# A change to a kernel

A Trainium2 kernel in raw Bass. Each change is traced through the code before it is run; then its result is given, and at the end why.

## The inputs

From the reference program:

~~~python
kernel_name = 'mk_audio_tower_d1_tok_audfeat256_c0a4a2'
~~~

The reference program's inputs, by name, type and shape:

~~~text
x: float32 [128, 1000, 16]
L0_tok_W: float32 [256, 256]
L0_tok_b: float32 [256]
L0_tok_gamma: float32 [256]
L0_tok_beta: float32 [256]
L0_attn_Wq: float32 [256, 256]
L0_attn_bq: float32 [256]
L0_attn_Wk: float32 [256, 256]
L0_attn_bk: float32 [256]
L0_attn_Wv: float32 [256, 256]
L0_attn_bv: float32 [256]
L0_attn_scale: float32 [1]
L0_ffn_router_w1: float32 [256, 128]
L0_ffn_router_b1: float32 [128]
L0_ffn_router_w2: float32 [128, 6]
L0_ffn_router_b2: float32 [6]
L0_ffn_expert_w1: float32 [6, 256, 256]
L0_ffn_expert_b1: float32 [6, 256]
L0_ffn_expert_w2: float32 [6, 256, 256]
L0_ffn_expert_b2: float32 [6, 256]
L0_ffn_expert_w3: float32 [6, 256, 256]
L0_ffn_expert_b3: float32 [6, 256]
~~~

## The kernel

This version passes the check below. Parts that the changes do not touch are left out, as marked.

~~~python
from contextlib import ExitStack
import numpy as np
import concourse.bass as bass
from concourse import mybir
F32 = mybir.dt.float32
F32R = mybir.dt.float32r
BF16 = mybir.dt.bfloat16
I32 = mybir.dt.int32
U32 = mybir.dt.uint32
ALU = mybir.AluOpType
ACT = mybir.ActivationFunctionType
AX_X = mybir.AxisListType.X
P = 128
BATCH, SEQ, FEAT = 128, 1000, 16
PATCH, STRIDE = 16, 8
TOK = (SEQ - PATCH) // STRIDE + 1
ROWS_X = SEQ * FEAT // P
D = 256
DC = D // P
NE, TOPK = 6, 2
E8 = 8
EPS = 1e-5
GB = 4
G = BATCH // GB
GT = GB * TOK
NTOK = BATCH * TOK
DEPTH = 5
RING = 3
TILE = 512
TB = TILE // P
REGION = NTOK + TILE
NT = (NTOK * TOPK + NE * (TILE - 1)) // TILE
REC = D + E8 + 1
SLOTS = 4
AHEAD = 2
NCHUNK = NE * 3 * DC
assert NCHUNK == G + DEPTH - 1
SMALL = 2 * DC + D + E8
LN1_N, AV_N, TOPK_N, POS_N = 25, 14, 25, 4
ADDED = 16 * TB
def wait(eng, sem, value):
    if value <= 0:
        return
    eng.wait_ge(sem, value)
def wait_apart(eng, sem, value, passed):
    eng.wait_ge(sem, value)
    eng.sem_inc(passed, 1)
def audio_tower(nc, x, tok_w, tok_b, tok_gamma, tok_beta, wq, bq, wk, bk, wv, bv, scale,
                rw1, rb1, rw2, rb2, eweights, esmall, out):
    with ExitStack() as ctx:
        def sb(name, shape, dt=F32):
            return ctx.enter_context(nc.sbuf_tensor(name, shape, dt))
        def sem(name):
            return ctx.enter_context(nc.semaphore(name))
        banks = [ctx.enter_context(nc.psum_tensor(f"bank{i}", [P, 512], F32)) for i in range(8)]
        rows_dram = nc.dram_tensor("expert_rows", [NE * REGION + TILE, REC], F32, kind="Internal").ap()
        split_dram = nc.dram_tensor("split_weights", [NCHUNK, P, 2 * D], F32, kind="Internal").ap()
        ident = sb("ident", [P, P])
        before = sb("before", [P, P], BF16)
# ... lines 60 to 72 left out
        pad_rows = sb("pad_rows", [P, TB, REC])
        h = sb("h", [P, RING, GB, D])
        rec = sb("rec", [P, RING, GB, REC])
# ... lines 76 to 90 left out
        place = sb("place", [P, RING, GB + 1, E8])
# ... lines 92 to 102 left out
        t_ge, t_prod = sb("t_ge", [1, NT, E8]), sb("t_prod", [1, NT, E8])
        t_row, t_exp, t_load = sb("t_row", [1, NT]), sb("t_exp", [1, NT]), sb("t_load", [1, NT])
        pad_at = sb("pad_at", [1, E8], I32)
        row_tab, exp_tab, load_tab = (sb(n, [1, NT], I32) for n in ("row_tab", "exp_tab", "load_tab"))
        t_seq, t_half, t_new = sb("t_seq", [1, NT]), sb("t_half", [1, NT + 1]), sb("t_new", [1, NT])
        add_tab = sb("add_tab", [1, NT], I32)
        w_sb = [sb(f"w_sb{i}", [P, 3, DC, 2, D], F32R) for i in range(SLOTS)]
        small = sb("small", [P, SLOTS, SMALL])
        xg = sb("xg", [P, SLOTS, TB, REC])
        with ExitStack() as part_a:
            def sba(name, shape, dt=F32):
                return part_a.enter_context(nc.sbuf_tensor(name, shape, dt))
# ... lines 115 to 137 left out
        gcol = sb("gcol", [P, 2, TB])
        S = {n: sem(n) for n in (
            "tok_loaded", "const_loaded", "pool_const", "dve_const", "invs", "proj_high", "proj_low", "bias_zero",
            "w_high", "w_low", "dummy_cleared", "xT_high", "xT_low", "xn1T_low", "tok_ps", "ln1", "rstd1", "rstd2", "rstd3", "xn1_ready", "xn1T_ps", "xn1T_sb",
            "qk_ps", "qk_sb", "v_ps", "v_ready", "scores_ps", "score_max", "probs_ready", "pT_ps", "pT_sb",
            "av_ps", "av", "xn2_ready", "xn2T_ps", "xn2T_sb", "rh_ps", "rh_sb", "logits_ps", "topk", "gate_exp",
            "pos_ps", "pos", "table", "pads_written", "routed",
            "txT_ps", "tx_act", "tx_lo", "h1_ps", "h1_v", "h1_split", "h2_ps", "h2_v", "h2_split",
            "tail_kept", "y_ps", "y_dve", "y_gated", "dve_passed", "pool_passed", "sp_passed", "first_loaded")}
        x_loaded = [sem(f"x_loaded{i}") for i in range(RING)]
        h2_stored = [sem(f"h2_stored{i}") for i in range(RING)]
        scattered = [sem(f"scattered{i}") for i in range(RING)]
        raw_loaded = [sem(f"raw_loaded{i}") for i in range(RING)]
        w_stored = [sem(f"w_stored{i}") for i in range(RING)]
        rows_loaded = [sem(f"rows_loaded{i}") for i in range(SLOTS)]
        w_loaded = [sem(f"w_loaded{i}") for i in range(SLOTS)]
        y_added = [sem(f"y_added{i}") for i in range(2)]
        N_TOK = 16 * 3
        N_CONST = 16 * 14
        def uses(slot):
            return (G - slot + RING - 1) // RING
        def pipeline(step):
            def straight(it):
                def group_of(s):
                    g = it - s
                    return (g, g % RING, g // RING) if 0 <= g < G else None
                step(it, group_of)
            for it in range(G + DEPTH - 1):
                straight(it)
        def slot_of(it, group_of):
            return it % RING, it // RING
        def bank_read(eng, *uses):
            for s, g, count in uses:
                if 0 <= g < G:
                    eng.wait_ge(s, count)
                    return
        def landed(t, slot, rnd):
            return (rnd * (SLOTS // 2) + slot // 2 + 1) * ADDED if t >= 0 else 0
        def tiles(step):
            for t in range(NT + 1):
                step(t, t % SLOTS, t // SLOTS)
        block = ctx.enter_context(nc.Block())
        @block.sync
        def _(sp):
            def const(dst, src):
                sp.dma_start(dst, src).then_inc(S["const_loaded"], 16)
            def load_x(g, slot):
                wait(sp, S["xT_low"], g - RING + 1)
                sp.dma_start(x_in[:, slot, :], x[:, bass.ds(g * (GB * ROWS_X), GB * ROWS_X)]
                             ).then_inc(x_loaded[slot], 16)
            def load_chunk(n, slot, rnd):
                wait(sp, S["w_low"], n - RING + 1)
                sp.dma_start(raw_w[:, slot, :], eweights[bass.ds(n, 1), :, :].rearrange("o p n -> (o p) n")
                             ).then_inc(raw_loaded[slot], 16)
# ... lines 192 to 200 left out
            const(rb2_bc[:], rb2.to_broadcast([P, NE]))
            const(rb1_col[:], rb1)
            load_chunk(0, 0, 0)
            sp.wait_ge(S["pool_const"], 8)
            sp.dma_start(out[NTOK:NTOK + TILE, :].rearrange("(p j) n -> p j n", p=P),
                         pad_rows[:, :, 0:D]).then_inc(S["dummy_cleared"], 16)
            sp.dma_start(rows_dram[NE * REGION:NE * REGION + TILE, :].rearrange("(p j) n -> p (j n)", p=P),
                         pad_rows[:].rearrange("p j n -> p (j n)")).then_inc(S["dummy_cleared"], 16)
            def step(it, group_of):
                slot_it, rnd_it = slot_of(it, group_of)
                if it + 1 < G:
                    load_x(it + 1, (slot_it + 1) % RING)
                if it + 1 < NCHUNK:
                    load_chunk(it + 1, (slot_it + 1) % RING, rnd_it)
                sp.wait_ge(S["w_low"], it + 1)
                sp.wait_ge(S["w_high"], it + 1)
                sp.dma_start(split_dram[bass.ds(it, 1), :, :].rearrange("o p n -> (o p) n"),
                             half_w[:, slot_it, :, :].rearrange("p b n -> p (b n)").bitcast(F32)
                             ).then_inc(w_stored[slot_it], 16)
                if G - 1 <= it < G - 1 + AHEAD:
                    slot = it - (G - 1)
                    for i in range(RING):
                        sp.wait_ge(w_stored[i], 16 * (3 * DC // RING))
                    sp.dma_start(w_sb[slot][:].rearrange("p a c b n -> p (a c) (b n)").bitcast(F32),
                                 split_dram[0:3 * DC, :, :].rearrange("q p n -> p q n")).then_inc(S["first_loaded"], 16)
                    sp.dma_start(small[:, slot, :], esmall[0, :, :]).then_inc(S["first_loaded"], 16)
                if group_of(2):
                    g, slot, rnd = group_of(2)
                    sp.wait_ge(S["av"], g * AV_N + 1 + GB)
                    sp.dma_start(out[bass.ds(g * GT, GT), :].rearrange("(b p) n -> p b n", p=TOK),
                                 h[0:TOK, slot, :, :]).then_inc(h2_stored[slot], 16)
            pipeline(step)
            sp.wait_ge(S["table"], 1)
            for e in range(NE):
                at = sp.value_load(pad_at[0:1, e:e + 1], min_val=0, max_val=NE * REGION)
                sp.dma_start(rows_dram[bass.ds(at, TILE), :].rearrange("(p j) n -> p (j n)", p=P),
                             pad_rows[:].rearrange("p j n -> p (j n)")).then_inc(S["pads_written"], 16)
            sp.wait_ge(S["table"], 14)
            for i in range(RING):
                sp.wait_ge(w_stored[i], 16 * (NCHUNK // RING))
            def expert_of(t):
                return (sp.value_load(exp_tab[0:1, bass.ds(t, 1)], min_val=0, max_val=NE - 1),
                        sp.value_load(load_tab[0:1, bass.ds(t, 1)], min_val=0, max_val=1))
            def load_weights(slot, expert, fresh):
                sp.dma_start(w_sb[slot][:].rearrange("p a c b n -> p (a c) (b n)").bitcast(F32),
                             split_dram[bass.ds(expert * (3 * DC), 3 * DC), :, :].rearrange("q p n -> p q n"),
                             cond=fresh != 0).then_inc(w_loaded[slot], 16)
                sp.dma_start(small[:, slot, :], esmall[bass.ds(expert, 1), :, :].rearrange("o p n -> (o p) n"),
                             cond=fresh != 0).then_inc(w_loaded[slot], 16)
            def row_of(t):
                return sp.value_load(row_tab[0:1, bass.ds(t, 1)], min_val=0, max_val=NE * REGION)
            def load_rows(slot, row):
                sp.dma_start(xg[:, slot, :, :].rearrange("p j n -> p (j n)"),
                             rows_dram[bass.ds(row, TILE), :].rearrange("(p j) n -> p (j n)", p=P)
                             ).then_inc(rows_loaded[slot], 16)
            sp.wait_ge(S["first_loaded"], 32 * AHEAD)
            load_weights(0, *expert_of(0))
            first_rows = [row_of(t) for t in range(SLOTS)]
            first_experts = [expert_of(t) for t in range(1, SLOTS)]
            for i in range(RING):
                sp.wait_ge(h2_stored[i], 16 * uses(i))
                sp.wait_ge(scattered[i], 16 * GB * TOPK * uses(i))
            sp.wait_ge(S["dummy_cleared"], 32)
            sp.wait_ge(S["pads_written"], 16 * NE)
            sp.sem_inc(S["routed"], 1)
            load_rows(0, first_rows[0])
            for t in range(1, SLOTS):
                load_rows(t, first_rows[t])
                load_weights(t, *first_experts[t - 1])
            def load_tile(t, slot, rnd):
                if t < SLOTS or t >= NT:
                    return
                wait_apart(sp, S["txT_ps"], (t - SLOTS + 1) * 2, S["sp_passed"])
                wait_apart(sp, S["tail_kept"], (t - SLOTS + 1) * 2, S["sp_passed"])
                load_rows(slot, row_of(t))
                wait_apart(sp, S["y_dve"], (t - SLOTS + 1) * 4, S["sp_passed"])
                load_weights(slot, *expert_of(t))
            tiles(load_tile)
            for i in range(2):
                sp.wait_ge(y_added[i], (NT - i + 1) // 2 * ADDED)
        @block.gpsimd
        def _(pool):
            done = S["pool_const"]
            pool.memset(ident[:], 0.0).then_inc(done, 1)
            pool.memset(before[:], 0.0).then_inc(done, 1)
            pool.memset(ones[:], 1.0).then_inc(done, 1)
            pool.memset(pad_rows[:], 0.0).then_inc(done, 1)
            pool.wait_ge(done, 4)
            pool.affine_select(out=ident[:], in_=ident[:], compare_op=ALU.not_equal, fill=1.0, base=0,
                               pattern=[[-1, P]], channel_multiplier=1).then_inc(done, 1)
            pool.affine_select(out=before[:], in_=before[:], compare_op=ALU.is_ge, fill=1.0, base=0,
                               pattern=[[-1, P]], channel_multiplier=1).then_inc(done, 1)
# ... lines 293 to 312 left out
            def inverse_std(which, ready, g):
                pool.tensor_scalar(vareps[0:TOK, which, :], mv[0:TOK, which, :, 1], EPS, None,
                                   ALU.add).then_inc(ready, 1)
                pool.wait_ge(ready, g * 2 + 1)
                pool.tensor_tensor(rstd[0:TOK, which, :], vareps[0:TOK, which, :], neghalf[0:TOK, :],
                                   ALU.pow).then_inc(ready, 1)
            def scatter(slot, pieces):
                for n in pieces:
                    j, k = divmod(n, TOPK)
                    pool.indirect_dma_start(
                        rows_dram, bass.IndirectOffsetOnAxis(ap=row_i[0:TOK, slot, j, k:k + 1], axis=0),
                        rec[0:TOK, slot, j, :], None).then_inc(scattered[slot], 16)
            def step(it, group_of):
                x0, x2, x4, x5 = (group_of(s) for s in (0, 2, 4, 5))
                if x0:
                    g, slot, rnd = x0
                    wait_apart(pool, S["ln1"], g * LN1_N + 2 * GB, S["pool_passed"])
                    inverse_std(0, S["rstd1"], g)
                if x5:
                    scatter(x5[1], range(3, 6))
                if x0:
                    g, slot, rnd = x0
                    wait(pool, S["xn1_ready"], g * GB)
                    wait_apart(pool, S["ln1"], g * LN1_N + 6 * GB, S["pool_passed"])
                    inverse_std(1, S["rstd2"], g)
                if x5:
                    scatter(x5[1], range(6, 8))
                if x2:
                    g, slot, rnd = x2
                    wait(pool, S["xn2_ready"], g * GB)
                    wait_apart(pool, S["av"], g * AV_N + 1 + 3 * GB, S["pool_passed"])
                    inverse_std(2, S["rstd3"], g)
                if x4:
                    g, slot, rnd = x4
                    pool.wait_ge(S["pos"], (g + 1) * POS_N)
                    pool.wait_ge(S["topk"], (g + 1) * TOPK_N)
                    wait_apart(pool, S["xn2_ready"], (g + 1) * GB, S["pool_passed"])
                    scatter(slot, range(3 if g < G - 1 else GB * TOPK))
            pipeline(step)
            pool.wait_ge(S["routed"], 1)
            pool.wait_ge(S["table"], 15)
            def add_tile(t, slot, rnd):
                if t == 0:
                    return
                s = (slot - 1) % SLOTS
                ys = (slot - 1) % 2
                if t in (2, 3):
                    pool.wait_ge(y_added[1 - ys], ADDED)
                elif t > 3:
                    at = pool.value_load(add_tab[0:1, bass.ds(t - 1, 1)], min_val=ADDED, max_val=NT * ADDED)
                    pool.wait_ge(y_added[1 - ys], at)
                wait_apart(pool, S["y_gated"], t * TB, S["pool_passed"])
                for j in range(TB):
                    pool.indirect_dma_start(
                        out, bass.IndirectOffsetOnAxis(ap=tail[:, s, j, E8:].bitcast(I32), axis=0),
                        yo[:, ys, j, :], None, compute_op=ALU.add).then_inc(y_added[ys], 16)
            tiles(add_tile)
        @block.tensor
        def _(pe):
            pe.wait_ge(S["pool_const"], 19)
            def product(bank, lhs, rhs, first, last):
                for n, (a, b) in enumerate(((0, 0), (0, 1), (1, 0))):
                    mm = pe.matmul(bank, lhs[a], rhs[b], start=(first and n == 0), stop=(last and n == 2))
                return mm
            def step(it, group_of):
# ... lines 378 to 445 left out
                if x4:
# ... lines 447 to 450 left out
                    W = GB * E8
# ... lines 452 to 512 left out
            def turn(t, slot, rnd):
                pe.wait_ge(rows_loaded[slot], rnd * 16 + 16)
                for c in range(DC):
                    wait(pe, S["tx_act"], t * 4 - 3 + c)
                    for j in range(TB):
                        mm = pe.transpose(banks[c][:, j * P:(j + 1) * P], xg[:, slot, j, c * P:(c + 1) * P], ident[:])
                    mm.then_inc(S["txT_ps"], 1)
            def layer(slot, n, bank, hi, lo, read, count, done):
                w = w_sb[slot]
                for m in range(DC):
                    wait(pe, read, count + m)
                    for c in range(DC):
                        for p, (wh, act) in enumerate(((0, hi), (0, lo), (1, hi))):
                            mm = pe.matmul(banks[bank + m][:], w[:, n, c, wh, m * P:(m + 1) * P], act[:, c, :],
                                           start=(c == 0 and p == 0), stop=(c == DC - 1 and p == 2))
                    mm.then_inc(done, 1)
            def tile_step(t, slot, rnd):
                if t < NT:
                    pe.wait_ge(w_loaded[slot], rnd * 32 + 32)
                    pe.wait_ge(S["tx_lo"], t * 2 + 2)
                    pe.wait_ge(S["tx_act"], t * 4 + 4)
                    layer(slot, 0, 2, x_hi, x_lo, S["h1_v"], t * 2 - 1, S["h1_ps"])
                if t + 1 < NT:
                    nxt = (slot + 1) % SLOTS
                    turn(t + 1, nxt, rnd + (slot + 1) // SLOTS)
                if t >= 1:
                    w = w_sb[(slot - 1) % SLOTS]
                    pe.wait_ge(S["h2_split"], t * 4)
                    for b in range(2):
                        wait(pe, S["y_dve"], (t - 1) * 4 - 1 + b)
                        for j in (2 * b, 2 * b + 1):
                            for c in range(DC):
                                for p, (act, wh) in enumerate(((h2_hi, 0), (h2_lo, 0), (h2_hi, 1))):
                                    mm = pe.matmul(banks[6 + b][:, (j % 2) * D:(j % 2 + 1) * D],
                                                   act[:, c, j * P:(j + 1) * P], w[:, 2, c, wh, :],
                                                   start=(c == 0 and p == 0), stop=(c == DC - 1 and p == 2))
                        mm.then_inc(S["y_ps"], 1)
                if t < NT:
                    pe.wait_ge(S["h1_split"], t * 4 + 4)
                    layer(slot, 1, 4, h1_hi, h1_lo, S["h2_v"], t * 2 - 1, S["h2_ps"])
            turn(0, 0, 0)
            tiles(tile_step)
        @block.scalar
        def _(act):
            def const(dst, src):
                act.dma_start(dst, src).then_inc(S["const_loaded"], 16)
# ... lines 559 to 565 left out
            def high_halves(n):
                act.activation(proj[n][:, 0, :, :], proj_raw[n][:], ACT.Identity).then_inc(S["proj_high"], 1)
            def high_bias(n):
                for r in (0, 32):
                    act.activation(bias_row[n][r:r + 1, :], bias_raw[n][r:r + 1, :], ACT.Identity
                                   ).then_inc(S["proj_high"], 1)
            act.wait_ge(S["tok_loaded"], N_TOK)
            act.wait_ge(S["pool_const"], 19)
            high_halves("tok")
            high_bias("tok")
            def step(it, group_of):
# ... lines 577 to 663 left out
                                       banks[6 + pair][0:TOK, :].rearrange("p (b n) -> p b n", b=2),
                                       ACT.Identity).then_inc(S["v_ready"], 1)
            pipeline(step)
            def read_rows(t):
                for c in range(DC):
                    act.wait_ge(S["txT_ps"], t * 2 + c + 1)
                    if c == 0:
                        wait(act, S["tx_lo"], t * 2)
                    act.activation(xv[:, c, :], banks[c][:], ACT.Identity).then_inc(S["tx_act"], 1)
                for c in range(DC):
                    act.wait_ge(S["tx_act"], t * 4 + 1 + c)
                    act.activation(x_hi[:, c, :], xv[:, c, :], ACT.Identity).then_inc(S["tx_act"], 1)
            def tile_step(t, slot, rnd):
                if t < NT:
                    for m in range(DC):
                        if m == 0:
                            act.wait_ge(w_loaded[slot], rnd * 32 + 32)
                        act.wait_ge(S["h1_ps"], t * 2 + m + 1)
                        wait(act, S["h1_split"], t * 4 - 2 + 2 * m)
                        act.activation(h1v[:, m, :], banks[2 + m][:], ACT.Relu,
# ... lines 684 to 701 left out
        def _(v):
            def low_halves(n, high):
                v.wait_ge(S["proj_high"], high)
                v.tensor_tensor(proj[n][:, 1, :, :], proj_raw[n][:], proj[n][:, 0, :, :].bitcast(F32),
                                ALU.subtract).then_inc(S["proj_low"], 1)
            def low_bias(n, high):
                v.wait_ge(S["proj_high"], high)
                v.tensor_tensor(bias_row[n][32:33, :], bias_raw[n][32:33, :], bias_row[n][32:33, :].bitcast(F32),
                                ALU.subtract).then_inc(S["proj_low"], 1)
            v.wait_ge(S["tok_loaded"], N_TOK)
            v.wait_ge(S["pool_const"], 19)
            low_halves("tok", 1)
            low_bias("tok", 3)
            R = slice(0, TOK)
            def embedded(j):
                return banks[6 + j // 2][R, (j % 2) * D:(j % 2 + 1) * D]
# ... lines 718 to 727 left out
            def step(it, group_of):
# ... lines 729 to 765 left out
                if x4:
# ... lines 767 to 771 left out
                    v.tensor_tensor(place[R, slot, :, :],
                                    banks[4][R, 0:(GB + 1) * E8].rearrange("p (b e) -> p b e", e=E8),
                                    carry.unsqueeze(1).to_broadcast([TOK, GB + 1, E8]), ALU.add).then_inc(S["pos"], 1)
                if x0:
                    g, slot, rnd = x0
                    at = g * LN1_N
                    v.wait_ge(S["rstd1"], g * 2 + 2)
                    for j in range(GB):
                        v.scalar_tensor_tensor(out=y[R, j, :], in0=embedded(j), scalar=mv[R, 0, j, 0:1],
# ... lines 781 to 798 left out
                    v.tensor_reduce(rowf[R, :, :], placed[R, :, :, :], AX_X, ALU.add).then_inc(S["pos"], 1)
                    v.wait_ge(S["pos"], at + 3)
                    wait(v, scattered[slot], rnd * (16 * GB * TOPK))
                    v.tensor_copy(row_i[R, slot, :, :], rowf[R, :, :]).then_inc(S["pos"], 1)
# ... lines 803 to 828 left out
            def group(col):
                return col.unsqueeze(2).to_broadcast([TOK, GB, E8])
# ... lines 831 to 885 left out
            def made(ins):
                ins.then_inc(s, 1)
                n[0] += 1
                v.wait_ge(s, n[0])
# ... lines 890 to 901 left out
            made(v.tensor_reduce(t_row[:], t_prod[:, :, 0:NE], AX_X, ALU.add))
            made(v.scalar_tensor_tensor(out=t_row[:], in0=t_iota[:], scalar=float(TILE), in1=t_row[:],
                                        op0=ALU.mult, op1=ALU.add))
            made(v.tensor_scalar(row_tab[:], t_row[:], float(NE * REGION), None, ALU.min))
            made(v.tensor_reduce(t_exp[:], t_ge[:, :, 0:NE - 1], AX_X, ALU.add))
            v.tensor_copy(exp_tab[:], t_exp[:])
            v.tensor_scalar(t_load[:, 0:AHEAD], t_exp[:, 0:AHEAD], 0.0, None, ALU.not_equal)
            v.memset(t_load[:, AHEAD:SLOTS], 1.0)
            v.tensor_tensor(t_load[:, SLOTS:NT], t_exp[:, SLOTS:NT], t_exp[:, 0:NT - SLOTS], ALU.not_equal
                            ).then_inc(S["dve_const"], 1)
            v.wait_ge(S["dve_const"], 1)
            v.tensor_copy(load_tab[:], t_load[:]).then_inc(s, 1)
            v.tensor_tensor(t_seq[:], t_exp[:], t_ge[:, :, NE - 1], ALU.add).then_inc(S["dve_const"], 1)
            v.wait_ge(S["dve_const"], 2)
            v.tensor_tensor(t_new[:, 1:NT], t_seq[:, 1:NT], t_seq[:, 0:NT - 1], ALU.not_equal
                            ).then_inc(S["dve_const"], 1)
            v.wait_ge(S["dve_const"], 3)
            v.tensor_tensor(t_new[:, 1:NT], t_new[:, 1:NT], t_ge[:, 1:NT, NE - 1], ALU.max).then_inc(S["dve_const"], 1)
            v.wait_ge(S["dve_const"], 4)
            v.scalar_tensor_tensor(out=t_new[:, 1:NT], in0=t_new[:, 1:NT], scalar=float(ADDED), in1=t_half[:, 1:NT],
                                   op0=ALU.mult, op1=ALU.add).then_inc(S["dve_const"], 1)
            v.wait_ge(S["dve_const"], 5)
            v.tensor_copy(add_tab[:, 1:NT], t_new[:, 1:NT]).then_inc(S["table"], 1)
            def split_low(lo, val, hi, ready):
                v.tensor_tensor(lo, val, hi.bitcast(F32), ALU.subtract).then_inc(ready, 1)
# ... lines 927 to 929 left out
                v.tensor_copy(tail[:, slot, :, 0:E8], xg[:, slot, :, D:D + E8]).then_inc(S["tail_kept"], 1)
# ... lines 931 to 941 left out
            def tile_step(t, slot, rnd):
# ... lines 943 to 946 left out
                if t >= 1:
                    p, ys = (slot - 1) % SLOTS, (slot - 1) % 2
                    at = (t - 1) * 4
                    wait(v, S["y_gated"], (t - 2) * TB)
                    wait(v, y_added[ys], landed(t - 3, (slot - 3) % SLOTS, rnd - (1 if slot < 3 else 0)))
                    v.wait_ge(w_loaded[p], (rnd - (1 if p == SLOTS - 1 else 0)) * 32 + 32)
                    v.tensor_tensor(gsel[:], tail[:, p, :, 0:E8],
                                    small[:, p, 2 * DC + D:SMALL].unsqueeze(1).to_broadcast([P, TB, E8]),
                                    ALU.mult).then_inc(S["y_dve"], 1)
                    v.wait_ge(S["y_dve"], at + 1)
                    v.tensor_reduce(gcol[:, ys, :], gsel[:], AX_X, ALU.add).then_inc(S["y_dve"], 1)
# ... lines 958 to 967 left out
def kernel(**inputs):
# ... lines 969 to 971 left out
    def columns(v):
        return np.moveaxis(v.reshape(*v.shape[:-1], DC, P), -1, -2)
    onehot = np.broadcast_to(np.eye(NE, E8, dtype=np.float32)[:, None, :], (NE, P, E8))
    small = np.concatenate([columns(a["L0_ffn_expert_b1"]), columns(a["L0_ffn_expert_b2"]),
                            np.broadcast_to(a["L0_ffn_expert_b3"][:, None, :], (NE, P, D)), onehot], axis=2)
# ... lines 977 to 990 left out
    for name, v in arrays.items():
        v = np.ascontiguousarray(v)
        feeds[f"in_{name}"] = v
        args.append(nc.dram_tensor(f"in_{name}", v.shape, mybir.dt.from_np(v.dtype), kind="ExternalInput").ap())
    out = nc.dram_tensor("out", [NTOK + TILE, D], F32, kind="ExternalOutput").ap()
    audio_tower(nc, *args, out)
    r = run(nc, [feeds], core_ids=[0])
    return r.results[0]["out"][:NTOK].reshape(BATCH, TOK, D)
~~~

## The check

Each version is built for the chip and then run in the instruction-level simulator with its race detector on. The run must end, and the outputs must be finite and agree with the reference within bounds. A version can fail by a data race, a semaphore race, a deadlock, NaN or inf, wrong values, a read of memory that it has not written, or a refusal by the build. The simulator fills memory that was never written with NaN and refuses most reads of bytes that still belong to an earlier tile.

## Change 1, to the kernel above

~~~diff
--- before.py
+++ after.py
@@ -32,12 +32,21 @@
 NT = (NTOK * TOPK + NE * (TILE - 1)) // TILE
 REC = D + E8 + 1
 SLOTS = 4
+WSLOTS = 2
 AHEAD = 2
 NCHUNK = NE * 3 * DC
 assert NCHUNK == G + DEPTH - 1
 SMALL = 2 * DC + D + E8
 LN1_N, AV_N, TOPK_N, POS_N = 25, 14, 25, 4
 ADDED = 16 * TB
+SPARE = NT - NTOK * TOPK // TILE
+LAST = 3
+LAST_RING = (G - LAST) % RING
+SENT = 16 * GB * TOPK * len(range(LAST_RING, G - LAST, RING))
+ALL_SENT = SENT + 16 * GB * TOPK * LAST
+SPARED = 16 * (2 + SPARE)
+ALL_PADS = SPARED + 16 * NE
+ROWS_AT, EXPERTS_AT, ADDS_AT = 16, 18, 19
 def wait(eng, sem, value):
     if value <= 0:
         return
@@ -53,7 +62,7 @@
         def sem(name):
             return ctx.enter_context(nc.semaphore(name))
         banks = [ctx.enter_context(nc.psum_tensor(f"bank{i}", [P, 512], F32)) for i in range(8)]
-        rows_dram = nc.dram_tensor("expert_rows", [NE * REGION + TILE, REC], F32, kind="Internal").ap()
+        rows_dram = nc.dram_tensor("expert_rows", [NE * REGION + SPARE * TILE, REC], F32, kind="Internal").ap()
         split_dram = nc.dram_tensor("split_weights", [NCHUNK, P, 2 * D], F32, kind="Internal").ap()
         ident = sb("ident", [P, P])
         before = sb("before", [P, P], BF16)
@@ -104,9 +113,13 @@
         t_row, t_exp, t_load = sb("t_row", [1, NT]), sb("t_exp", [1, NT]), sb("t_load", [1, NT])
         pad_at = sb("pad_at", [1, E8], I32)
         row_tab, exp_tab, load_tab = (sb(n, [1, NT], I32) for n in ("row_tab", "exp_tab", "load_tab"))
+        t_wload, wload_tab = sb("t_wload", [1, NT]), sb("wload_tab", [1, NT], I32)
+        t_seen, t_more, t_room = sb("t_seen", [1, E8]), sb("t_more", [1, E8]), sb("t_room", [1, SLOTS, NE - 1])
+        t_left, t_need = sb("t_left", [1, SLOTS]), sb("t_need", [1, 2, SLOTS])
+        need_tab = sb("need_tab", [1, 2, SLOTS], I32)
         t_seq, t_half, t_new = sb("t_seq", [1, NT]), sb("t_half", [1, NT + 1]), sb("t_new", [1, NT])
         add_tab = sb("add_tab", [1, NT], I32)
-        w_sb = [sb(f"w_sb{i}", [P, 3, DC, 2, D], F32R) for i in range(SLOTS)]
+        w_sb = [sb(f"w_sb{i}", [P, 3, DC, 2, D], F32R) for i in range(WSLOTS)]
         small = sb("small", [P, SLOTS, SMALL])
         xg = sb("xg", [P, SLOTS, TB, REC])
         with ExitStack() as part_a:
@@ -138,10 +151,10 @@
         gcol = sb("gcol", [P, 2, TB])
         S = {n: sem(n) for n in (
             "tok_loaded", "const_loaded", "pool_const", "dve_const", "invs", "proj_high", "proj_low", "bias_zero",
-            "w_high", "w_low", "dummy_cleared", "xT_high", "xT_low", "xn1T_low", "tok_ps", "ln1", "rstd1", "rstd2", "rstd3", "xn1_ready", "xn1T_ps", "xn1T_sb",
+            "w_high", "w_low", "xT_high", "xT_low", "xn1T_low", "tok_ps", "ln1", "rstd1", "rstd2", "rstd3", "xn1_ready", "xn1T_ps", "xn1T_sb",
             "qk_ps", "qk_sb", "v_ps", "v_ready", "scores_ps", "score_max", "probs_ready", "pT_ps", "pT_sb",
             "av_ps", "av", "xn2_ready", "xn2T_ps", "xn2T_sb", "rh_ps", "rh_sb", "logits_ps", "topk", "gate_exp",
-            "pos_ps", "pos", "table", "pads_written", "routed",
+            "pos_ps", "pos", "table", "pads_written", "seen",
             "txT_ps", "tx_act", "tx_lo", "h1_ps", "h1_v", "h1_split", "h2_ps", "h2_v", "h2_split",
             "tail_kept", "y_ps", "y_dve", "y_gated", "dve_passed", "pool_passed", "sp_passed", "first_loaded")}
         x_loaded = [sem(f"x_loaded{i}") for i in range(RING)]
@@ -150,7 +163,8 @@
         raw_loaded = [sem(f"raw_loaded{i}") for i in range(RING)]
         w_stored = [sem(f"w_stored{i}") for i in range(RING)]
         rows_loaded = [sem(f"rows_loaded{i}") for i in range(SLOTS)]
-        w_loaded = [sem(f"w_loaded{i}") for i in range(SLOTS)]
+        w_loaded = [[sem(f"w{n + 1}_loaded{i}") for n in range(3)] for i in range(WSLOTS)]
+        small_loaded = [sem(f"small_loaded{i}") for i in range(SLOTS)]
         y_added = [sem(f"y_added{i}") for i in range(2)]
         N_TOK = 16 * 3
         N_CONST = 16 * 14
@@ -164,6 +178,12 @@
                 step(it, group_of)
             for it in range(G + DEPTH - 1):
                 straight(it)
+        def write_pads(eng, experts):
+            eng.wait_ge(S["table"], 1)
+            for e in experts:
+                at = eng.value_load(pad_at[0:1, e:e + 1], min_val=0, max_val=NE * REGION)
+                eng.dma_start(rows_dram[bass.ds(at, TILE), :].rearrange("(p j) n -> p (j n)", p=P),
+                              pad_rows[:].rearrange("p j n -> p (j n)")).then_inc(S["pads_written"], 16)
         def slot_of(it, group_of):
             return it % RING, it // RING
         def bank_read(eng, *uses):
@@ -171,6 +191,8 @@
                 if 0 <= g < G:
                     eng.wait_ge(s, count)
                     return
+        def fetched(slot, rnd):
+            return (rnd * (SLOTS // WSLOTS) + slot // WSLOTS + 1) * 16
         def landed(t, slot, rnd):
             return (rnd * (SLOTS // 2) + slot // 2 + 1) * ADDED if t >= 0 else 0
         def tiles(step):
@@ -201,13 +223,20 @@
             const(rb2_bc[:], rb2.to_broadcast([P, NE]))
             const(rb1_col[:], rb1)
             load_chunk(0, 0, 0)
-            sp.wait_ge(S["pool_const"], 8)
-            sp.dma_start(out[NTOK:NTOK + TILE, :].rearrange("(p j) n -> p j n", p=P),
-                         pad_rows[:, :, 0:D]).then_inc(S["dummy_cleared"], 16)
-            sp.dma_start(rows_dram[NE * REGION:NE * REGION + TILE, :].rearrange("(p j) n -> p (j n)", p=P),
-                         pad_rows[:].rearrange("p j n -> p (j n)")).then_inc(S["dummy_cleared"], 16)
+            def spare_rows():
+                for i in range(2):
+                    sp.dma_start(out[NTOK + i * TILE:NTOK + (i + 1) * TILE, :].rearrange("(p j) n -> p j n", p=P),
+                                 pad_rows[:, :, 0:D]).then_inc(S["pads_written"], 16)
+                for i in range(SPARE):
+                    at = NE * REGION + i * TILE
+                    src = pad_rows[:] if i % 2 == 0 else xg[:, 0, :, :]
+                    sp.dma_start(rows_dram[at:at + TILE, :].rearrange("(p j) n -> p (j n)", p=P),
+                                 src.rearrange("p j n -> p (j n)")).then_inc(S["pads_written"], 16)
+            sp.wait_ge(S["pool_const"], 19)
             def step(it, group_of):
                 slot_it, rnd_it = slot_of(it, group_of)
+                if it == DEPTH:
+                    spare_rows()
                 if it + 1 < G:
                     load_x(it + 1, (slot_it + 1) % RING)
                 if it + 1 < NCHUNK:
@@ -230,52 +259,73 @@
                     sp.dma_start(out[bass.ds(g * GT, GT), :].rearrange("(b p) n -> p b n", p=TOK),
                                  h[0:TOK, slot, :, :]).then_inc(h2_stored[slot], 16)
             pipeline(step)
-            sp.wait_ge(S["table"], 1)
-            for e in range(NE):
-                at = sp.value_load(pad_at[0:1, e:e + 1], min_val=0, max_val=NE * REGION)
-                sp.dma_start(rows_dram[bass.ds(at, TILE), :].rearrange("(p j) n -> p (j n)", p=P),
-                             pad_rows[:].rearrange("p j n -> p (j n)")).then_inc(S["pads_written"], 16)
-            sp.wait_ge(S["table"], 14)
-            for i in range(RING):
-                sp.wait_ge(w_stored[i], 16 * (NCHUNK // RING))
+            write_pads(sp, range(NE // 2))
             def expert_of(t):
-                return (sp.value_load(exp_tab[0:1, bass.ds(t, 1)], min_val=0, max_val=NE - 1),
-                        sp.value_load(load_tab[0:1, bass.ds(t, 1)], min_val=0, max_val=1))
-            def load_weights(slot, expert, fresh):
-                sp.dma_start(w_sb[slot][:].rearrange("p a c b n -> p (a c) (b n)").bitcast(F32),
-                             split_dram[bass.ds(expert * (3 * DC), 3 * DC), :, :].rearrange("q p n -> p q n"),
-                             cond=fresh != 0).then_inc(w_loaded[slot], 16)
-                sp.dma_start(small[:, slot, :], esmall[bass.ds(expert, 1), :, :].rearrange("o p n -> (o p) n"),
-                             cond=fresh != 0).then_inc(w_loaded[slot], 16)
+                return sp.value_load(exp_tab[0:1, bass.ds(t, 1)], min_val=0, max_val=NE - 1)
+            def load_layers(t, layers):
+                expert = expert_of(t)
+                fresh = sp.value_load(wload_tab[0:1, bass.ds(t, 1)], min_val=0, max_val=1)
+                for n in layers:
+                    sp.dma_start(w_sb[t % WSLOTS][:, n, :, :, :].rearrange("p c b n -> p c (b n)").bitcast(F32),
+                                 split_dram[bass.ds(expert * (3 * DC) + n * DC, DC), :, :].rearrange("q p n -> p q n"),
+                                 cond=fresh != 0).then_inc(w_loaded[t % WSLOTS][n], 16)
+            def load_small(t):
+                expert = expert_of(t)
+                fresh = sp.value_load(load_tab[0:1, bass.ds(t, 1)], min_val=0, max_val=1)
+                sp.dma_start(small[:, t % SLOTS, :], esmall[bass.ds(expert, 1), :, :].rearrange("o p n -> (o p) n"),
+                             cond=fresh != 0).then_inc(small_loaded[t % SLOTS], 16)
             def row_of(t):
-                return sp.value_load(row_tab[0:1, bass.ds(t, 1)], min_val=0, max_val=NE * REGION)
+                return sp.value_load(row_tab[0:1, bass.ds(t, 1)], min_val=0, max_val=NE * REGION + (SPARE - 1) * TILE)
             def load_rows(slot, row):
                 sp.dma_start(xg[:, slot, :, :].rearrange("p j n -> p (j n)"),
                              rows_dram[bass.ds(row, TILE), :].rearrange("(p j) n -> p (j n)", p=P)
                              ).then_inc(rows_loaded[slot], 16)
+            def first_tile_rows(t):
+                row = row_of(t)
+                sent = sp.value_load(need_tab[0:1, 0, t:t + 1], min_val=SENT, max_val=ALL_SENT)
+                wait_apart(sp, scattered[LAST_RING], sent, S["sp_passed"])
+                padded = sp.value_load(need_tab[0:1, 1, t:t + 1], min_val=SPARED, max_val=ALL_PADS)
+                wait_apart(sp, S["pads_written"], padded, S["sp_passed"])
+                load_rows(t, row)
+            for i in range(RING):
+                sp.wait_ge(scattered[i], 16 * GB * TOPK * len(range(i, G - LAST, RING)))
+            sp.wait_ge(S["pads_written"], SPARED)
+            sp.wait_ge(S["table"], ROWS_AT)
+            first_tile_rows(0)
+            sp.wait_ge(S["table"], EXPERTS_AT)
             sp.wait_ge(S["first_loaded"], 32 * AHEAD)
-            load_weights(0, *expert_of(0))
-            first_rows = [row_of(t) for t in range(SLOTS)]
-            first_experts = [expert_of(t) for t in range(1, SLOTS)]
             for i in range(RING):
-                sp.wait_ge(h2_stored[i], 16 * uses(i))
-                sp.wait_ge(scattered[i], 16 * GB * TOPK * uses(i))
-            sp.wait_ge(S["dummy_cleared"], 32)
-            sp.wait_ge(S["pads_written"], 16 * NE)
-            sp.sem_inc(S["routed"], 1)
-            load_rows(0, first_rows[0])
-            for t in range(1, SLOTS):
-                load_rows(t, first_rows[t])
-                load_weights(t, *first_experts[t - 1])
-            def load_tile(t, slot, rnd):
-                if t < SLOTS or t >= NT:
-                    return
-                wait_apart(sp, S["txT_ps"], (t - SLOTS + 1) * 2, S["sp_passed"])
-                wait_apart(sp, S["tail_kept"], (t - SLOTS + 1) * 2, S["sp_passed"])
-                load_rows(slot, row_of(t))
-                wait_apart(sp, S["y_dve"], (t - SLOTS + 1) * 4, S["sp_passed"])
-                load_weights(slot, *expert_of(t))
-            tiles(load_tile)
+                sp.wait_ge(w_stored[i], 16 * (NCHUNK // RING))
+            load_small(0)
+            load_layers(0, range(3))
+            first_tile_rows(1)
+            load_small(1)
+            load_layers(1, range(3))
+            for t in range(2, SLOTS):
+                first_tile_rows(t)
+                load_small(t)
+            sp.wait_ge(scattered[LAST_RING], ALL_SENT)
+            sp.wait_ge(S["pads_written"], ALL_PADS)
+            def next_rows(t):
+                if t < NT:
+                    wait_apart(sp, S["txT_ps"], (t - SLOTS + 1) * 2, S["sp_passed"])
+                    wait_apart(sp, S["tail_kept"], (t - SLOTS + 1) * 2, S["sp_passed"])
+                    load_rows(t % SLOTS, row_of(t))
+            next_rows(SLOTS)
+            for t in range(NT):
+                if t + WSLOTS < NT:
+                    wait_apart(sp, S["h1_ps"], (t + 1) * 2, S["sp_passed"])
+                    load_layers(t + WSLOTS, (0,))
+                next_rows(t + SLOTS + 1)
+                if 1 <= t < NT - 1:
+                    wait_apart(sp, S["y_ps"], t * 2, S["sp_passed"])
+                    load_layers(t + 1, (2,))
+                if 1 <= t < NT - SLOTS + 1:
+                    wait_apart(sp, S["y_dve"], t * 4, S["sp_passed"])
+                    load_small(t + SLOTS - 1)
+                if t + WSLOTS < NT:
+                    wait_apart(sp, S["h2_ps"], (t + 1) * 2, S["sp_passed"])
+                    load_layers(t + WSLOTS, (1,))
             for i in range(2):
                 sp.wait_ge(y_added[i], (NT - i + 1) // 2 * ADDED)
         @block.gpsimd
@@ -285,7 +335,10 @@
             pool.memset(before[:], 0.0).then_inc(done, 1)
             pool.memset(ones[:], 1.0).then_inc(done, 1)
             pool.memset(pad_rows[:], 0.0).then_inc(done, 1)
-            pool.wait_ge(done, 4)
+            pool.memset(xg[:, 0, :, :], 0.0).then_inc(done, 1)
+            pool.wait_ge(done, 5)
+            pool.iota(xg[:, 0, :, D + E8:REC].bitcast(I32).rearrange("p j o -> p (j o)"), [[1, TB]], base=NTOK + TILE,
+                      channel_multiplier=TB).then_inc(done, 1)
             pool.affine_select(out=ident[:], in_=ident[:], compare_op=ALU.not_equal, fill=1.0, base=0,
                                pattern=[[-1, P]], channel_multiplier=1).then_inc(done, 1)
             pool.affine_select(out=before[:], in_=before[:], compare_op=ALU.is_ge, fill=1.0, base=0,
@@ -316,12 +369,13 @@
                 pool.wait_ge(ready, g * 2 + 1)
                 pool.tensor_tensor(rstd[0:TOK, which, :], vareps[0:TOK, which, :], neghalf[0:TOK, :],
                                    ALU.pow).then_inc(ready, 1)
-            def scatter(slot, pieces):
+            def scatter(g, slot, pieces):
+                sent = scattered[slot if g < G - LAST else LAST_RING]
                 for n in pieces:
                     j, k = divmod(n, TOPK)
                     pool.indirect_dma_start(
                         rows_dram, bass.IndirectOffsetOnAxis(ap=row_i[0:TOK, slot, j, k:k + 1], axis=0),
-                        rec[0:TOK, slot, j, :], None).then_inc(scattered[slot], 16)
+                        rec[0:TOK, slot, j, :], None).then_inc(sent, 16)
             def step(it, group_of):
                 x0, x2, x4, x5 = (group_of(s) for s in (0, 2, 4, 5))
                 if x0:
@@ -329,14 +383,14 @@
                     wait_apart(pool, S["ln1"], g * LN1_N + 2 * GB, S["pool_passed"])
                     inverse_std(0, S["rstd1"], g)
                 if x5:
-                    scatter(x5[1], range(3, 6))
+                    scatter(x5[0], x5[1], range(3, 6))
                 if x0:
                     g, slot, rnd = x0
                     wait(pool, S["xn1_ready"], g * GB)
                     wait_apart(pool, S["ln1"], g * LN1_N + 6 * GB, S["pool_passed"])
                     inverse_std(1, S["rstd2"], g)
                 if x5:
-                    scatter(x5[1], range(6, 8))
+                    scatter(x5[0], x5[1], range(6, 8))
                 if x2:
                     g, slot, rnd = x2
                     wait(pool, S["xn2_ready"], g * GB)
@@ -347,10 +401,12 @@
                     pool.wait_ge(S["pos"], (g + 1) * POS_N)
                     pool.wait_ge(S["topk"], (g + 1) * TOPK_N)
                     wait_apart(pool, S["xn2_ready"], (g + 1) * GB, S["pool_passed"])
-                    scatter(slot, range(3 if g < G - 1 else GB * TOPK))
+                    scatter(g, slot, range(3 if g < G - 1 else GB * TOPK))
             pipeline(step)
-            pool.wait_ge(S["routed"], 1)
-            pool.wait_ge(S["table"], 15)
+            for i in range(RING):
+                pool.wait_ge(h2_stored[i], 16 * uses(i))
+            pool.wait_ge(S["pads_written"], SPARED)
+            pool.wait_ge(S["table"], ADDS_AT)
             def add_tile(t, slot, rnd):
                 if t == 0:
                     return
@@ -369,7 +425,7 @@
             tiles(add_tile)
         @block.tensor
         def _(pe):
-            pe.wait_ge(S["pool_const"], 19)
+            pe.wait_ge(S["pool_const"], 21)
             def product(bank, lhs, rhs, first, last):
                 for n, (a, b) in enumerate(((0, 0), (0, 1), (1, 0))):
                     mm = pe.matmul(bank, lhs[a], rhs[b], start=(first and n == 0), stop=(last and n == 2))
@@ -518,7 +574,7 @@
                         mm = pe.transpose(banks[c][:, j * P:(j + 1) * P], xg[:, slot, j, c * P:(c + 1) * P], ident[:])
                     mm.then_inc(S["txT_ps"], 1)
             def layer(slot, n, bank, hi, lo, read, count, done):
-                w = w_sb[slot]
+                w = w_sb[slot % WSLOTS]
                 for m in range(DC):
                     wait(pe, read, count + m)
                     for c in range(DC):
@@ -528,7 +584,7 @@
                     mm.then_inc(done, 1)
             def tile_step(t, slot, rnd):
                 if t < NT:
-                    pe.wait_ge(w_loaded[slot], rnd * 32 + 32)
+                    pe.wait_ge(w_loaded[slot % WSLOTS][0], fetched(slot, rnd))
                     pe.wait_ge(S["tx_lo"], t * 2 + 2)
                     pe.wait_ge(S["tx_act"], t * 4 + 4)
                     layer(slot, 0, 2, x_hi, x_lo, S["h1_v"], t * 2 - 1, S["h1_ps"])
@@ -536,7 +592,9 @@
                     nxt = (slot + 1) % SLOTS
                     turn(t + 1, nxt, rnd + (slot + 1) // SLOTS)
                 if t >= 1:
-                    w = w_sb[(slot - 1) % SLOTS]
+                    w = w_sb[(slot - 1) % WSLOTS]
+                    pe.wait_ge(w_loaded[(slot - 1) % WSLOTS][2],
+                               fetched((slot - 1) % SLOTS, rnd - (1 if slot == 0 else 0)))
                     pe.wait_ge(S["h2_split"], t * 4)
                     for b in range(2):
                         wait(pe, S["y_dve"], (t - 1) * 4 - 1 + b)
@@ -548,6 +606,7 @@
                                                    start=(c == 0 and p == 0), stop=(c == DC - 1 and p == 2))
                         mm.then_inc(S["y_ps"], 1)
                 if t < NT:
+                    pe.wait_ge(w_loaded[slot % WSLOTS][1], fetched(slot, rnd))
                     pe.wait_ge(S["h1_split"], t * 4 + 4)
                     layer(slot, 1, 4, h1_hi, h1_lo, S["h2_v"], t * 2 - 1, S["h2_ps"])
             turn(0, 0, 0)
@@ -570,7 +629,7 @@
                     act.activation(bias_row[n][r:r + 1, :], bias_raw[n][r:r + 1, :], ACT.Identity
                                    ).then_inc(S["proj_high"], 1)
             act.wait_ge(S["tok_loaded"], N_TOK)
-            act.wait_ge(S["pool_const"], 19)
+            act.wait_ge(S["pool_const"], 21)
             high_halves("tok")
             high_bias("tok")
             def step(it, group_of):
@@ -664,6 +723,7 @@
                                        banks[6 + pair][0:TOK, :].rearrange("p (b n) -> p b n", b=2),
                                        ACT.Identity).then_inc(S["v_ready"], 1)
             pipeline(step)
+            write_pads(act, range(NE // 2, NE))
             def read_rows(t):
                 for c in range(DC):
                     act.wait_ge(S["txT_ps"], t * 2 + c + 1)
@@ -677,7 +737,7 @@
                 if t < NT:
                     for m in range(DC):
                         if m == 0:
-                            act.wait_ge(w_loaded[slot], rnd * 32 + 32)
+                            act.wait_ge(small_loaded[slot], rnd * 16 + 16)
                         act.wait_ge(S["h1_ps"], t * 2 + m + 1)
                         wait(act, S["h1_split"], t * 4 - 2 + 2 * m)
                         act.activation(h1v[:, m, :], banks[2 + m][:], ACT.Relu,
@@ -709,7 +769,7 @@
                 v.tensor_tensor(bias_row[n][32:33, :], bias_raw[n][32:33, :], bias_row[n][32:33, :].bitcast(F32),
                                 ALU.subtract).then_inc(S["proj_low"], 1)
             v.wait_ge(S["tok_loaded"], N_TOK)
-            v.wait_ge(S["pool_const"], 19)
+            v.wait_ge(S["pool_const"], 21)
             low_halves("tok", 1)
             low_bias("tok", 3)
             R = slice(0, TOK)
@@ -772,6 +832,12 @@
                     v.tensor_tensor(place[R, slot, :, :],
                                     banks[4][R, 0:(GB + 1) * E8].rearrange("p (b e) -> p b e", e=E8),
                                     carry.unsqueeze(1).to_broadcast([TOK, GB + 1, E8]), ALU.add).then_inc(S["pos"], 1)
+                if x4 and x4[0] == G - LAST - 1:
+                    seen = place[0:1, x4[1], GB, :]
+                    v.wait_ge(S["pos"], x4[0] * POS_N + 1)
+                    v.tensor_copy(t_seen[:], seen)
+                    v.tensor_tensor(t_more[:, 0:NE - 1], seen[:, 1:NE], seen[:, 0:NE - 1], ALU.subtract
+                                    ).then_inc(S["seen"], 1)
                 if x0:
                     g, slot, rnd = x0
                     at = g * LN1_N
@@ -902,7 +968,17 @@
             made(v.tensor_reduce(t_row[:], t_prod[:, :, 0:NE], AX_X, ALU.add))
             made(v.scalar_tensor_tensor(out=t_row[:], in0=t_iota[:], scalar=float(TILE), in1=t_row[:],
                                         op0=ALU.mult, op1=ALU.add))
-            made(v.tensor_scalar(row_tab[:], t_row[:], float(NE * REGION), None, ALU.min))
+            v.tensor_copy(row_tab[:], t_row[:])
+            v.wait_ge(S["seen"], 1)
+            made(v.tensor_tensor(t_room[:], t_ge[:, 0:SLOTS, 0:NE - 1],
+                                 t_more[:, 0:NE - 1].unsqueeze(1).to_broadcast([1, SLOTS, NE - 1]), ALU.mult))
+            made(v.tensor_reduce(t_left[:], t_room[:], AX_X, ALU.add))
+            made(v.scalar_tensor_tensor(out=t_left[:], in0=t_left[:], scalar=t_seen[:, 0:1], in1=t_row[:, 0:SLOTS],
+                                        op0=ALU.add, op1=ALU.subtract))
+            v.tensor_scalar(t_need[:, 1, :], t_left[:], float(TILE), float(ALL_PADS - SPARED), ALU.is_lt, ALU.mult)
+            made(v.tensor_scalar(t_need[:, 0, :], t_left[:], float(TILE), float(ALL_SENT - SENT), ALU.is_lt, ALU.mult))
+            v.tensor_scalar(need_tab[:, 1, :], t_need[:, 1, :], float(SPARED), None, ALU.add)
+            made(v.tensor_scalar(need_tab[:, 0, :], t_need[:, 0, :], float(SENT), None, ALU.add))
             made(v.tensor_reduce(t_exp[:], t_ge[:, :, 0:NE - 1], AX_X, ALU.add))
             v.tensor_copy(exp_tab[:], t_exp[:])
             v.tensor_scalar(t_load[:, 0:AHEAD], t_exp[:, 0:AHEAD], 0.0, None, ALU.not_equal)
@@ -910,13 +986,16 @@
             v.tensor_tensor(t_load[:, SLOTS:NT], t_exp[:, SLOTS:NT], t_exp[:, 0:NT - SLOTS], ALU.not_equal
                             ).then_inc(S["dve_const"], 1)
             v.wait_ge(S["dve_const"], 1)
-            v.tensor_copy(load_tab[:], t_load[:]).then_inc(s, 1)
+            v.tensor_copy(load_tab[:], t_load[:])
+            v.tensor_scalar(t_wload[:, 0:WSLOTS], t_exp[:, 0:WSLOTS], 0.0, None, ALU.not_equal)
+            v.tensor_tensor(t_wload[:, WSLOTS:NT], t_exp[:, WSLOTS:NT], t_exp[:, 0:NT - WSLOTS], ALU.not_equal
+                            ).then_inc(S["dve_const"], 1)
+            v.wait_ge(S["dve_const"], 2)
+            v.tensor_copy(wload_tab[:], t_wload[:]).then_inc(s, 1)
             v.tensor_tensor(t_seq[:], t_exp[:], t_ge[:, :, NE - 1], ALU.add).then_inc(S["dve_const"], 1)
-            v.wait_ge(S["dve_const"], 2)
+            v.wait_ge(S["dve_const"], 3)
             v.tensor_tensor(t_new[:, 1:NT], t_seq[:, 1:NT], t_seq[:, 0:NT - 1], ALU.not_equal
                             ).then_inc(S["dve_const"], 1)
-            v.wait_ge(S["dve_const"], 3)
-            v.tensor_tensor(t_new[:, 1:NT], t_new[:, 1:NT], t_ge[:, 1:NT, NE - 1], ALU.max).then_inc(S["dve_const"], 1)
             v.wait_ge(S["dve_const"], 4)
             v.scalar_tensor_tensor(out=t_new[:, 1:NT], in0=t_new[:, 1:NT], scalar=float(ADDED), in1=t_half[:, 1:NT],
                                    op0=ALU.mult, op1=ALU.add).then_inc(S["dve_const"], 1)
@@ -949,7 +1028,7 @@
                     at = (t - 1) * 4
                     wait(v, S["y_gated"], (t - 2) * TB)
                     wait(v, y_added[ys], landed(t - 3, (slot - 3) % SLOTS, rnd - (1 if slot < 3 else 0)))
-                    v.wait_ge(w_loaded[p], (rnd - (1 if p == SLOTS - 1 else 0)) * 32 + 32)
+                    v.wait_ge(small_loaded[p], (rnd - (1 if p == SLOTS - 1 else 0)) * 16 + 16)
                     v.tensor_tensor(gsel[:], tail[:, p, :, 0:E8],
                                     small[:, p, 2 * DC + D:SMALL].unsqueeze(1).to_broadcast([P, TB, E8]),
                                     ALU.mult).then_inc(S["y_dve"], 1)
@@ -992,7 +1071,7 @@
         v = np.ascontiguousarray(v)
         feeds[f"in_{name}"] = v
         args.append(nc.dram_tensor(f"in_{name}", v.shape, mybir.dt.from_np(v.dtype), kind="ExternalInput").ap())
-    out = nc.dram_tensor("out", [NTOK + TILE, D], F32, kind="ExternalOutput").ap()
+    out = nc.dram_tensor("out", [NTOK + 2 * TILE, D], F32, kind="ExternalOutput").ap()
     audio_tower(nc, *args, out)
     r = run(nc, [feeds], core_ids=[0])
     return r.results[0]["out"][:NTOK].reshape(BATCH, TOK, D)
~~~

### Trace

1. Hunks in order.
 - Constants: WSLOTS=2, SPARE, LAST, LAST_RING, SENT, ALL_SENT, SPARED, ALL_PADS and the table marks 16/18/19.
 - `rows_dram` grows to SPARE spare tiles, and `out` to 2*TILE spare rows.
 - New tables: `t_wload`, `wload_tab`, `t_seen`, `t_more`, `t_room`, `t_left`, `t_need`, `need_tab`. `w_sb` has 2 buffers.
 - `dummy_cleared` and `routed` go, `seen` comes. `w_loaded` is per buffer and layer, and `small_loaded` is new.
 - `write_pads` is shared by SP and Activation. `spare_rows` runs at it == 5 and increments `pads_written`.
 - SP's tail is rewritten: early first tiles and per-layer weight loads.
 - Pool: a memset and iota of `xg[:, 0]`. The last three groups' scatters count on one semaphore. Pool waits on `h2_stored`, SPARED and ADDS_AT.
 - PE, Activation and Vector: new wait names and counts, the `seen` copy, the table arithmetic, and the `t_ge` max removed.

2. Constants. TOK = 124, NTOK = 15872, G = 32, NT = 34810//512 = 67. SPARE = 67-62 = 5 and LAST_RING = 29%3 = 2. SENT = 128*9 = 1152 and ALL_SENT = 1536. SPARED = 16*7 = 112 and ALL_PADS = 208. At least 62 real tiles exist, so at most 5 dummies. The bound `NE * REGION + (SPARE - 1) * TILE` and the DRAM size agree.

3. Table counts. Formerly `load_tab` was 14 and `add_tab` 15, so the `t_row` result was 11. Now room is 12, the reduce 13, the subtraction 14, need 15, `need_tab` 16, `t_exp` 17, `wload_tab` 18 and `add_tab` 19. These match 16, 18 and 19. `row_tab` precedes the increment to 16 on the strict-FIFO Vector queue. `dve_const` runs 1 (load), 2 (wload), 3 (seq), 4 (new), 5, and each wait matches.

4. `pool_const` gains a memset and an iota, 19 to 21. PE, Activation and Vector wait 21, and SP waits 19. SP needs pad_rows, formerly complete by 8 and so by 10 now, and `xg[:, 0]`, complete by increment 6. 19 covers both. Pool lines after the affine selects are left out, so any waits inside them are not judged.

5. Weights. Tile t uses buffer t%2, and `fetched` gives (t//2+1)*16: 16, 16, 32 for t = 0, 1, 2, and 544 for t = 66. Layer 0 of t+2 loads after `h1_ps` (t+1)*2, layer 1 after `h2_ps` (t+1)*2, and layer 2 of t+1 after `y_ps` t*2, when tile t-1 is done with that buffer. Last trips: t = 64 loads layers 0 and 1 of tile 66, and t = 65 loads its layer 2. PE waits on each semaphore before the use that releases the next load, so one load is in flight per semaphore.

6. `small`: t = 1 loads tile 4 after `y_dve` 4, when tile 0 is finished. t = 63 loads tile 66. Act and Vector wait rnd*16+16. First loads precede through `first_loaded` 64.

7. Could the new SP order deadlock? At t, `next_rows(t+5)` needs txT_ps (t+2)*2. PE issues turn(t+1) inside step t after layer 0 of t, whose weights went out at SP trip t-2. Layer 2 of t-1 and layer 1 of t also went out at trip t-2. On the printed lines the order goes forward; Vector's tail wait is partly left out (rows_low, tile_step).

8. Scatter semaphores. Groups 29, 30 and 31 count on scattered[2]. Vector's `wait(v, scattered[slot], rnd * (16 * GB * TOPK))` needs 1280 for group 30 (slot 0, ten earlier groups) and 1280 for group 31, both met. Group 29 waits 1152 before `row_i` is written, hence before any of the last three groups scatter. So a wait of 1152 on scattered[2] can be met only by groups 2 to 26. That partial wait is clean.

9. The other partial wait: `pads_written` at SPARED = 112. Who increments it?
 - SP at it == 5: two `out` DMAs and five `rows_dram` DMAs, 7*16 = 112.
 - SP after the pipeline: `write_pads(sp, range(NE // 2))`, 3*16 = 48.
 - Activation after its pipeline: `write_pads(act, range(NE // 2, NE))`, 3*16 = 48.

 Then SP runs `sp.wait_ge(S["pads_written"], SPARED)`, and Pool has the same wait. Must the seven spare DMAs land before the pads begin? `write_pads` waits only on `eng.wait_ge(S["table"], 1)`, a Vector increment.

10. Is there another ordering of spares before pads? `pads_written` formerly had one printed wait, at 96, now removed, and the diff adds only the waits at 112, `padded` and 208. A hidden unchanged wait on the spares is implausible, since the spares did not count on that name before. Activation's three pads go on another issuing queue. The Trainium skill says completion is not FIFO even for one issuing engine, and that two DMAs in flight sharing a semaphore let a wait pass on the later one's increments. By counts, 48+48 from pads plus 16 from one spare make 112 with six spares outstanding.

11. What rides on that wait? SP then issues `load_rows(0, ...)`, overwriting `xg[:, 0]`, the source of spares 1 and 3. Pool adds into `out[NTOK:]`, the target of the two `out` spares. The removed code had `dummy_cleared` waited at its full 32 and `pads_written` at its full 96, so each wait named all its increments. In time the spares go out some thirty iterations earlier and will almost surely have landed; the defect is one of ordering. `first_tile_rows` repeats it when `padded` is 112.

12. Remaining places. `seen` is read after `pos` x4*4+1. In `t_left`, t_ge times the differences plus seen[0] gives the current expert's filled end, less `t_row`. Under 512, the tile waits for all scatters and pads.

13. Removing the `t_ge` max: consecutive dummies alternate between `pad_rows` (indices from NTOK) and `xg` (from NTOK+512). Tile k-2 is covered by Vector's `landed(t - 3, ...)` wait. The first dummy changes `t_seq`, so it waits for its predecessor.

14. First tiles now start before `w_stored` and the last scatters are waited for. `rec`, `h`, `xg` and `place` lie outside part_a. Where `half_w` and `xv` lie is left out, so no finding there.

15. Weighing. Tables, weights, scatters and dummies close on printed lines. The wait of 112 on `pads_written` does not: increments from two queues with no wait between can meet it. It exists on every schedule as an ordering fault, and it is met before the data accesses depending on it. The forecast is a semaphore race. The doubt is whether the detector reports it when the spares have in fact long landed.

Verdict before the run: it fails with a semaphore race (chance of passing: 36 in 100).

### Result

The version passed the check. It also gave the right result on a Trainium2 chip.

## Why change 1 passed

A near version failed with a semaphore race:

~~~text
SemaphoreRace: SP (I-449) waits for semaphore $144 late_sent >= 16, which can be met by Pool (I-12511) (incremented it to 16) and also by Pool (I-12588) (incremented it to 384): on hardware the wait may pass after either.
~~~

From that version to this one (the hunks that bear on the fault; 2 others are left out):

~~~diff
--- before.py
+++ after.py
@@ -42,5 +42,9 @@
 SPARE = NT - NTOK * TOPK // TILE
 LAST = 3
-ALL_SENT, ALL_PADS = 16 * LAST * GB * TOPK, 16 * NE
+LAST_RING = (G - LAST) % RING
+SENT = 16 * GB * TOPK * len(range(LAST_RING, G - LAST, RING))
+ALL_SENT = SENT + 16 * GB * TOPK * LAST
+SPARED = 16 * (2 + SPARE)
+ALL_PADS = SPARED + 16 * NE
 ROWS_AT, EXPERTS_AT, ADDS_AT = 16, 18, 19
 def wait(eng, sem, value):
@@ -223,10 +227,10 @@
                 for i in range(2):
                     sp.dma_start(out[NTOK + i * TILE:NTOK + (i + 1) * TILE, :].rearrange("(p j) n -> p j n", p=P),
-                                 pad_rows[:, :, 0:D]).then_inc(S["dummy_cleared"], 16)
+                                 pad_rows[:, :, 0:D]).then_inc(S["pads_written"], 16)
                 for i in range(SPARE):
                     at = NE * REGION + i * TILE
                     src = pad_rows[:] if i % 2 == 0 else xg[:, 0, :, :]
                     sp.dma_start(rows_dram[at:at + TILE, :].rearrange("(p j) n -> p (j n)", p=P),
-                                 src.rearrange("p j n -> p (j n)")).then_inc(S["dummy_cleared"], 16)
+                                 src.rearrange("p j n -> p (j n)")).then_inc(S["pads_written"], 16)
             sp.wait_ge(S["pool_const"], 19)
             def step(it, group_of):
@@ -279,11 +283,12 @@
             def first_tile_rows(t):
                 row = row_of(t)
-                for i, (of, every) in enumerate(((S["late_sent"], ALL_SENT), (S["pads_written"], ALL_PADS))):
-                    need = sp.value_load(need_tab[0:1, i, t:t + 1], min_val=16, max_val=every)
-                    wait_apart(sp, of, need, S["sp_passed"])
+                sent = sp.value_load(need_tab[0:1, 0, t:t + 1], min_val=SENT, max_val=ALL_SENT)
+                wait_apart(sp, scattered[LAST_RING], sent, S["sp_passed"])
+                padded = sp.value_load(need_tab[0:1, 1, t:t + 1], min_val=SPARED, max_val=ALL_PADS)
+                wait_apart(sp, S["pads_written"], padded, S["sp_passed"])
                 load_rows(t, row)
             for i in range(RING):
                 sp.wait_ge(scattered[i], 16 * GB * TOPK * len(range(i, G - LAST, RING)))
-            sp.wait_ge(S["dummy_cleared"], 16 * (2 + SPARE))
+            sp.wait_ge(S["pads_written"], SPARED)
             sp.wait_ge(S["table"], ROWS_AT)
             first_tile_rows(0)
@@ -366,5 +371,5 @@
                                    ALU.pow).then_inc(ready, 1)
             def scatter(g, slot, pieces):
-                sent = scattered[slot] if g < G - LAST else S["late_sent"]
+                sent = scattered[slot if g < G - LAST else LAST_RING]
                 for n in pieces:
                     j, k = divmod(n, TOPK)
@@ -401,5 +406,5 @@
             for i in range(RING):
                 pool.wait_ge(h2_stored[i], 16 * uses(i))
-            pool.wait_ge(S["dummy_cleared"], 16 * (2 + SPARE))
+            pool.wait_ge(S["pads_written"], SPARED)
             pool.wait_ge(S["table"], ADDS_AT)
             def add_tile(t, slot, rnd):
@@ -971,7 +976,8 @@
             made(v.scalar_tensor_tensor(out=t_left[:], in0=t_left[:], scalar=t_seen[:, 0:1], in1=t_row[:, 0:SLOTS],
                                         op0=ALU.add, op1=ALU.subtract))
-            v.tensor_scalar(t_need[:, 1, :], t_left[:], float(TILE), float(ALL_PADS - 16), ALU.is_lt, ALU.mult)
-            made(v.tensor_scalar(t_need[:, 0, :], t_left[:], float(TILE), float(ALL_SENT - 16), ALU.is_lt, ALU.mult))
-            made(v.tensor_scalar(need_tab[:], t_need[:], 16.0, None, ALU.add))
+            v.tensor_scalar(t_need[:, 1, :], t_left[:], float(TILE), float(ALL_PADS - SPARED), ALU.is_lt, ALU.mult)
+            made(v.tensor_scalar(t_need[:, 0, :], t_left[:], float(TILE), float(ALL_SENT - SENT), ALU.is_lt, ALU.mult))
+            v.tensor_scalar(need_tab[:, 1, :], t_need[:, 1, :], float(SPARED), None, ALU.add)
+            made(v.tensor_scalar(need_tab[:, 0, :], t_need[:, 0, :], float(SENT), None, ALU.add))
             made(v.tensor_reduce(t_exp[:], t_ge[:, :, 0:NE - 1], AX_X, ALU.add))
             v.tensor_copy(exp_tab[:], t_exp[:])
~~~

The tightest place is a wait for part of a shared semaphore. The near version set 24 scatters (16 * 24 = 384) on `late_sent`, and a tile needing none of them waited for 16. Pool issued I-12511 (to 16) and I-12588 (to 384); the message says either can meet that wait.

Now the low value is a finished sum. `scattered[slot if g < G - LAST else LAST_RING]` with SENT = 1152 counts nine groups, 2 to 26. Vector's `wait(v, scattered[slot], rnd * (16 * GB * TOPK))` requires 1152 at group 29 before its `row_i`, so no late scatter exists earlier.

SPARED = 112 likewise counts the seven spare DMAs. SP issues them at it == 5, then `load_chunk(6)` on the same queue, and at it == 6 passes `sp.wait_ge(S["w_low"], it + 1)`; the consumer's `raw_loaded` wait is likely in an unprinted line. The Trainium skill says a semaphore increment lands after every earlier write from that SDMA engine; 128-partition copies use all 16. Vector's `w_low` work likely also precedes `table`, which Activation's pads wait on. Which of these facts the checker credits is not shown.

The trace in hindsight. Steps 10, 11 and 15 went wrong. Step 9 said, correctly of the printed code, that `write_pads` waits "only on `eng.wait_ge(S["table"], 1)`", and step 10 took that as no ordering with the spares. It did not ask what SP and Vector had already observed. SP issues `load_x` and then `load_chunk` after `spare_rows()` in the same iteration, and must pass `sp.wait_ge(S["w_low"], it + 1)` in every later iteration, long before `write_pads`. Step 10 cited non-FIFO completion, but the Trainium skill's example is a later k = 1 DMA; here both transfers span 128 partitions, k = 16, and the strongly ordered increment covers earlier writes on each engine. So "six spares outstanding" cannot arise once a later chunk is fully seen. Step 11's "defect is one of ordering" and step 15's "exists on every schedule" fall with it. Step 8 closed the `scattered[2]` wait soundly, by Vector's wait, an order that the near version's wait for 16 on `late_sent` did not rest on. The check reported no such race, so the passing version does not have the fault named in step 15; the printed lines give the order except for links in unprinted lines, among them the `raw_loaded` wait and the `w_low` increments.

To carry over. When a wait takes an intermediate value of a semaphore shared by several DMAs, check that every further increment is ordered either after that wait or after the increments up to that value, including through a later full-width DMA of the same queue whose completion is waited on.
